# Gated cross-attention layer followed by a top-two mixture of experts

A Trainium2 kernel in Tile, and a series of changes to it. Each change is traced through the code, then its result is given.

The kernel handles 4096 tokens in eight groups of 512: each group runs attention on TensorE, its softmax on ScalarE and VectorE, and a top-two routing step that scatters token numbers and weights into `lists` in DRAM. `tabulate_early` and `tabulate_rest` cut the routed rows into blocks of `SB` = 264 that each belong to one expert; the first `NA` blocks come from the snapshot `lists_a`, taken after six groups are placed. For each block, `load_tokens` reads the list, `gather` fetches token rows by indirect DMA, `turn` transposes them, `load_expert` fetches three weight matrices and `experts` runs three layers. Blocks from number `NF` on run inside `tc.Switch`, whose case is chosen by a count read from `extra`. Semaphores are generated from accesses to tiles, slots are reused when a tile's accessors are done, and `tc.manual_schedule` keeps the named engines in the order of the code.

## The inputs

The reference program's inputs, by name, type and shape:

~~~text
x: float32 [16, 256, 512]
ctx_1024: float32 [16, 256, 512]
g_xattn: float32 [1]
g_ffn: float32 [1]
L0_xattn_Wq: float32 [512, 512]
L0_xattn_Wkv: float32 [512, 1024]
L0_ffn_gate_w: float32 [512, 8]
L0_ffn_gate_b: float32 [8]
L0_ffn_w1: float32 [8, 512, 512]
L0_ffn_b1: float32 [8, 512]
L0_ffn_w2: float32 [8, 512, 512]
L0_ffn_b2: float32 [8, 512]
L0_ffn_w3: float32 [8, 512, 512]
L0_ffn_b3: float32 [8, 512]
~~~

## The kernel

This version passes the check below.

~~~python
from contextlib import ExitStack
import concourse.bass as bass
import concourse.tile as tile
from concourse import mybir
from concourse.masks import make_identity
from concourse._compat import with_exitstack
F32 = mybir.dt.float32
I32 = mybir.dt.int32
SP = mybir.EngineType.SP
PE = mybir.EngineType.PE
ACT = mybir.EngineType.Activation
DVE = mybir.EngineType.DVE
POOL = mybir.EngineType.Pool
AF = mybir.ActivationFunctionType
ALU = mybir.AluOpType
AX = mybir.AxisListType
PSUM = bass.MemoryType.PSUM
DRAM = bass.MemoryType.DRAM
P = 128
LN_EPS = 1e-5
@with_exitstack
def flamingo_gated_layer(
    ctx: ExitStack,
    tc: tile.TileContext,
    x: bass.AP,
    x_t: bass.AP,
    context_t: bass.AP,
    g_xattn: bass.AP,
    g_ffn: bass.AP,
    wq_t: bass.AP,
    wk_t: bass.AP,
    wv: bass.AP,
    gate_w: bass.AP,
    gate_b: bass.AP,
    w1: bass.AP,
    w2: bass.AP,
    w3: bass.AP,
    b_all: bass.AP,
    out: bass.AP,
):
    nc = tc.nc
    B, S, D = x.shape
    E = gate_w.shape[1]
    NT = B * S
    NC = D // P
    G = 512
    NG = NT // G
    TG = G // P
    BG = G // S
    ST = S // P
    NTT = NT // P
    SB = 264
    SQ = P // 4
    SBT = -(-SB // SQ)
    SL = SBT * SQ
    K = 2
    NF = -(-NT * K // SB)
    NB = (NT * K + E * (SB - 1)) // SB
    NS = -(-NT // SB)
    NA = 7
    GA = NG - 2
    assert GA * G * K >= NA * SB + E * (SB - 1)
    CAP = NT + SB
    ZROW = E * CAP
    ROWS = -(-(ZROW + SL) // P) * P
    x_f = x.flatten_outer_dims()
    x_ct = x_t.rearrange("(c p) n -> p c n", p=P)
    c_ct = context_t.rearrange("(c p) n -> p c n", p=P)
    o_f = out.flatten_outer_dims()
    const = ctx.enter_context(tc.tile_pool(name="const", bufs=1))
    resid = ctx.enter_context(tc.tile_pool(name="resid", bufs=1))
    stat = ctx.enter_context(tc.tile_pool(name="stat", bufs=3))
    dram = ctx.enter_context(tc.tile_pool(name="dram", bufs=1, space=DRAM))
    xg = [resid.tile([P, TG, D], F32, tag=f"x{g}", name=f"x{g}") for g in range(NG)]
    def load_value(src, low, high, why, behind=None):
        loads, values = nc.values_load_multi_w_load_instructions(
            src, engines=[SP], min_val=low, max_val=high,
            skip_runtime_bounds_check_because=why, bass_reorder=False,
        )
        if behind is not None:
            for ins in loads:
                tc.add_manual_dep(
                    ins.ins, behind.ins.name,
                    mybir.DependencyInfo(
                        mybir.DependencyClass.NoSync, mybir.DependencyReason.DATA
                    ),
                    reason="registers are few",
                )
        return values[0]
    def load_on_all(src, low, high, why):
        _, values = nc.values_load_multi_w_load_instructions(
            src, engines=[PE, DVE, ACT, POOL, SP], min_val=low, max_val=high,
            skip_runtime_bounds_check_because=why, bass_reorder=False,
        )
        return values[0]
    def load_x(g):
        nc.sync.dma_start(
            xg[g], x_f[g * G : (g + 1) * G, :].rearrange("(t p) d -> p t d", p=P)
        )
    ident = const.tile([P, P], F32, name="ident")
    make_identity(nc, ident)
    neg_half = const.tile([P, TG], F32, name="neg_half")
    nc.gpsimd.memset(neg_half, -0.5)
    rank = const.tile([P, 1, E], F32, name="rank")
    for e in range(E):
        nc.gpsimd.memset(rank[:, :, e : e + 1], float(E - e))
    ones = const.tile([P, P], F32, name="ones")
    nc.gpsimd.memset(ones, 1.0)
    before = const.tile([P, P], F32, name="before")
    nc.gpsimd.affine_select(
        out=before, in_=ones, pattern=[[1, P]], compare_op=ALU.is_gt, fill=0.0,
        base=0, channel_multiplier=-1,
    )
    head = const.tile([P, E], F32, name="head")
    first = const.tile([P, E], F32, name="first")
    nc.gpsimd.iota(
        first, [[CAP, E]], base=0, channel_multiplier=0, allow_small_or_imprecise_dtypes=True
    )
    nc.vector.tensor_copy(head, first)
    g_raw = const.tile([P, 2], F32, name="g_raw")
    nc.scalar.dma_start(g_raw[:, 0:1], g_xattn.partition_broadcast(P))
    nc.scalar.dma_start(g_raw[:, 1:2], g_ffn.partition_broadcast(P))
    gate = const.tile([P, 2], F32, name="gate")
    nc.scalar.activation(gate, g_raw, AF.Tanh)
    EP = P // TG
    gw = const.tile([P, NC, EP], F32, name="gw")
    nc.gpsimd.memset(gw, 0.0)
    nc.scalar.dma_start(gw[:, :, :E], gate_w.rearrange("(c p) e -> p c e", p=P))
    gb = const.tile([BG * EP, 1], F32, name="gb")
    nc.gpsimd.memset(gb, 0.0)
    for b in range(BG):
        nc.scalar.dma_start(gb[b * EP : b * EP + E, :], gate_b.unsqueeze(1))
    picked = const.tile([P, NTT, EP], F32, name="picked")
    nc.gpsimd.memset(picked, 0.0)
    pickedT = const.tile([P, NG, P], F32, name="pickedT")
    vpart = const.tile([P, NC, NB], F32, name="vpart")
    pairs = const.tile([P, NTT, K, 2], I32, name="pairs")
    nc.gpsimd.iota(
        pairs[:, :, :, 0], [[P, NTT], [0, K]], base=0, channel_multiplier=1,
    )
    tokens = dram.tile([NT + 1, D], F32, name="tokens")
    lists = dram.tile([ROWS, 2], I32, name="lists")
    lists_a = dram.tile([ROWS, 2], I32, name="lists_a")
    def norms(g, tag):
        mv = stat.tile([P, TG, 2], F32, tag=f"mv{tag}", name="mv")
        for t in range(TG):
            st = stat.tile([P, 6], F32, tag="bn", name="bn")
            nc.vector.bn_stats(st, xg[g][:, t, :])
            nc.vector.bn_aggr(mv[:, t, :], st)
        return mv
    def deviations(mv, tag, times=1.0):
        veps = stat.tile([P, TG], F32, tag="veps", name="veps")
        nc.vector.tensor_scalar(veps, mv[:, :, 1], LN_EPS, times, ALU.add, ALU.mult)
        rstd = stat.tile([P, TG], F32, tag=f"rstd{tag}", name="rstd")
        nc.gpsimd.tensor_tensor(rstd, veps, neg_half, ALU.pow)
        return rstd
    gat = ctx.enter_context(tc.tile_pool(name="gat", bufs=1))
    tabs = ctx.enter_context(tc.tile_pool(name="tabs", bufs=1))
    none = gat.tile([P, ROWS // P, 2], I32, tag="xq", name="none")
    nc.gpsimd.memset(none[:, :, 0], NT)
    nc.gpsimd.memset(none[:, :, 1], 0)
    zeros = gat.tile([1, D], F32, tag="xnT", name="zeros")
    nc.gpsimd.memset(zeros, 0.0)
    def clear_lists():
        nc.sync.dma_start(lists.rearrange("(p r) k -> p r k", p=P), none)
        nc.sync.dma_start(tokens[NT:, :], zeros)
    rows1 = ctx.enter_context(tc.tile_pool(name="rows1", bufs=2))
    ps_t = ctx.enter_context(tc.tile_pool(name="ps_t", bufs=2, space=PSUM))
    def normalise(s):
        for t in range(TG):
            xn = gat.tile([P, D], F32, tag="xn", name="xn", bufs=5)
            nc.vector.tensor_scalar(
                xn, xg[s.g][:, t, :], s.mv[:, t, 0:1], s.rstd[:, t : t + 1],
                ALU.subtract, ALU.mult,
            )
            n0 = s.g * G + t * P
            nc.sync.dma_start(tokens[n0 : n0 + P, :], xn)
        s.xq = gat.tile([P, G // SQ, P], F32, tag="xq", name="xq")
        mine = tokens[s.g * G : (s.g + 1) * G, :]
        for q in range(4):
            nc.sync.dma_start(
                s.xq[q * SQ : (q + 1) * SQ],
                mine[:, q * P : (q + 1) * P].rearrange("(t p) d -> p t d", p=SQ),
            )
    def turn_rows(s):
        s.xnT = gat.tile([P, NC, G], F32, tag="xnT", name="xnT")
        turn_quarters(s.xnT, s.xq)
    def turn_quarters(out, quarters):
        nc.vector.transpose(
            out.rearrange("p c (t b) -> p t c b", b=SQ),
            quarters.rearrange("p t (c a) -> p t c a", a=SQ),
        )
    def logits(s):
        lp = ps_t.tile([P, S], F32, tag="pt", name="pt")
        for c in range(NC):
            for b in range(BG):
                nc.tensor.matmul(
                    lp[b * EP : (b + 1) * EP, :], gw[:, c, :],
                    s.xnT[:, c, b * S : (b + 1) * S],
                    start=(c == 0), stop=(c == NC - 1),
                )
        n = BG * EP
        pr = gat.tile([n, S], F32, tag="pr", name="pr")
        nc.scalar.activation(pr, lp[:n, :], AF.Identity, bias=gb)
        nmax = stat.tile([n, 1], F32, tag="gmax", name="gmax")
        nc.vector.tensor_reduce(nmax, pr, AX.X, ALU.max, negate=True)
        tot = stat.tile([n, 1], F32, tag="gtot", name="gtot")
        nc.scalar.activation(pr, pr, AF.Exp, bias=nmax, accum_out=tot)
        inv = stat.tile([n, 1], F32, tag="ginv", name="ginv")
        nc.vector.reciprocal(inv, tot)
        nc.vector.tensor_scalar(pr, pr, inv, None, ALU.mult)
        s.pr = pr
    def choose(s):
        pt = ps_t.tile([P, ST, BG, EP], F32, tag="pt", name="pt")
        n = BG * EP
        for t in range(ST):
            nc.tensor.transpose(
                pt[:, t].rearrange("p b e -> p (b e)"), s.pr[:, t * P : (t + 1) * P],
                ident[:n, :n],
            )
        probs = stat.tile([P, TG, E], F32, tag="probs", name="probs")
        nc.vector.tensor_copy(
            probs.rearrange("p (b t) e -> p t b e", b=BG), pt[:, :, :, :E]
        )
        shape = [P, TG, E]
        rank_bc = rank.broadcast_to(shape)
        left, s.hots = probs, []
        mine = pairs[:, s.g * TG : (s.g + 1) * TG, :, :].bitcast(F32)
        for i in range(K):
            top = mine[:, :, i, 1:2]
            nc.vector.tensor_reduce(top, left, AX.X, ALU.max)
            key = stat.tile(shape, F32, tag="key", name="key")
            nc.vector.tensor_tensor(key, left, top.broadcast_to(shape), ALU.is_equal)
            nc.vector.tensor_tensor(key, key, rank_bc, ALU.mult)
            best = stat.tile([P, TG, 1], F32, tag="best", name="best")
            nc.vector.tensor_reduce(best, key, AX.X, ALU.max)
            hot = stat.tile(shape, F32, tag=f"hot{i}", name=f"hot{i}")
            nc.vector.tensor_tensor(hot, rank_bc, best.broadcast_to(shape), ALU.is_equal)
            s.hots.append(hot)
            if i + 1 < K:
                left = stat.tile(shape, F32, tag="left", name="left")
                nc.vector.scalar_tensor_tensor(left, hot, -2.0, probs, ALU.mult, ALU.add)
        both = picked[:, s.g * TG : (s.g + 1) * TG, :E]
        nc.vector.tensor_tensor(both, s.hots[0], s.hots[1], ALU.add)
    def place(s):
        both = picked[:, s.g * TG : (s.g + 1) * TG, :]
        cps = ps_t.tile([P, 2, TG, E], F32, tag="pt", name="pt")
        nc.tensor.matmul(cps[:, 0], before, both[:, :, :E], start=True, stop=True)
        nc.tensor.matmul(cps[:, 1], ones, both[:, :, :E], start=True, stop=True)
        tps = ps_t.tile([P, P], F32, tag="pt", name="pt")
        nc.tensor.transpose(tps, both.rearrange("p t e -> p (t e)"), ident)
        slot = stat.tile([P, TG, E], F32, tag="slot", name="slot")
        for t in range(TG):
            nc.vector.tensor_tensor(slot[:, t, :], cps[:, 0, t, :], head, ALU.add)
            nc.vector.tensor_tensor(head, cps[:, 1, t, :], head, ALU.add)
        for i in range(K):
            nc.vector.tensor_tensor(s.hots[i], s.hots[i], slot, ALU.mult)
            row = stat.tile([P, TG, 1], F32, tag=f"row{i}", name=f"row{i}")
            nc.vector.tensor_reduce(row, s.hots[i], AX.X, ALU.add)
            idx = stat.tile([P, TG], I32, tag=f"idx{i}", name=f"idx{i}")
            nc.vector.tensor_copy(idx, row.rearrange("p t o -> p (t o)"))
            for t in range(TG):
                at = bass.IndirectOffsetOnAxis(ap=idx[:, t : t + 1], axis=0)
                ins = nc.gpsimd.indirect_dma_start(
                    out=lists, out_offset=at, in_=pairs[:, s.g * TG + t, i, :], in_offset=None
                )
                apart("lists", ins)
        nc.scalar.copy(pickedT[:, s.g, :], tps)
    def apart(group, ins):
        tc.declare_no_dep(ins.ins, group=group, reason="the rows are different")
        tc.add_to_no_dep_group(group, ins.ins)
    steps = tabs.tile([P, 1, NS], F32, name="steps")
    nc.gpsimd.iota(
        steps, [[0, 1], [SB, NS]], base=0, channel_multiplier=0,
        allow_small_or_imprecise_dtypes=True,
    )
    number = tabs.tile([P, NB, 1], F32, name="number")
    nc.gpsimd.iota(
        number, [[1, NB], [0, 1]], base=0, channel_multiplier=0,
        allow_small_or_imprecise_dtypes=True,
    )
    own = tabs.tile([P, NB, E], F32, name="own")
    table = tabs.tile([1, 2, NB], I32, name="table")
    def tabulate(begin, b0, n, whole):
        size = tabs.tile([P, E, 1], F32, tag="size", name="size")
        nc.vector.tensor_tensor(size, head.unsqueeze(2), begin.unsqueeze(2), ALU.subtract)
        if whole:
            nc.vector.tensor_scalar(size, size, float(1 - SB), None, ALU.add)
        shape = [P, E, NS]
        more = tabs.tile(shape, F32, tag="more", name="more")
        nc.vector.tensor_tensor(
            more, size.broadcast_to(shape), steps.broadcast_to(shape), ALU.is_gt
        )
        blocks = tabs.tile([P, E, 1], F32, tag="blocks", name="blocks")
        nc.vector.tensor_reduce(blocks, more, AX.X, ALU.add)
        until = tabs.tile([P, E + 1], F32, tag="until", name="until")
        nc.vector.memset(until, 0.0)
        for e in range(E):
            nc.vector.tensor_tensor(
                until[:, e + 1 : e + 2], until[:, e : e + 1], blocks[:, e, :], ALU.add
            )
        past = tabs.tile([P, NB, E + 1], F32, tag="past", name="past")[:, :n, :]
        shape = [P, n, E + 1]
        nc.vector.tensor_tensor(
            past, number[:, :n, :].broadcast_to(shape),
            until.unsqueeze(1).broadcast_to(shape), ALU.is_ge,
        )
        mine = own[:, b0 : b0 + n, :]
        nc.vector.tensor_tensor(mine, past[:, :, :E], past[:, :, 1:], ALU.subtract)
        shape = [P, n, E]
        base = tabs.tile([P, 1, E], F32, tag="base", name="base")
        nc.vector.scalar_tensor_tensor(
            base[:, 0, :], until[:, :E], -float(SB), begin, ALU.mult, ALU.add
        )
        nc.vector.tensor_scalar(base, base, -float(ZROW), None, ALU.add)
        at = tabs.tile([P, NB, E], F32, tag="at", name="at")[:, :n, :]
        nc.vector.scalar_tensor_tensor(
            at, number[:, :n, :].broadcast_to(shape), float(SB), base.broadcast_to(shape),
            ALU.mult, ALU.add,
        )
        nc.vector.tensor_tensor(at, at, mine, ALU.mult)
        place = tabs.tile([P, 2, NB, 1], F32, tag="place", name="place")[:, :, :n, :]
        nc.vector.tensor_reduce(place[:, 0], at, AX.X, ALU.add)
        nc.vector.tensor_scalar(place[:, 0], place[:, 0], float(ZROW), None, ALU.add)
        nc.vector.scalar_tensor_tensor(
            at, rank.broadcast_to(shape), -1.0, mine, ALU.mult, ALU.mult
        )
        nc.vector.tensor_reduce(place[:, 1], at, AX.X, ALU.add)
        nc.vector.tensor_scalar(
            place[:, 1], place[:, 1], float(E), float(E - 1), ALU.add, ALU.min
        )
        nc.vector.tensor_copy(
            table[:, :, b0 : b0 + n], place[:1].rearrange("p k b o -> p k (b o)")
        )
        return until
    def tabulate_early():
        tabulate(first, 0, NA, True)
    def tabulate_rest():
        taken = tabs.tile([P, E, 1], F32, name="taken")
        nc.vector.tensor_reduce(
            taken, own[:, :NA, :].rearrange("p b e -> p e b"), AX.X, ALU.add
        )
        begin = tabs.tile([P, E], F32, name="begin")
        nc.vector.scalar_tensor_tensor(
            begin, taken.rearrange("p e o -> p (e o)"), float(SB), first, ALU.mult, ALU.add
        )
        until = tabulate(begin, NA, NB - NA, False)
        extra = tabs.tile([1, 1], I32, name="extra")
        nc.vector.tensor_scalar(extra, until[:1, E:], -float(NF - NA), None, ALU.add)
        return extra
    issued = []
    def load_start(b):
        behind = issued[-1] if issued else None
        return load_value(
            table[:, 0, b : b + 1], 0, ZROW, "an entry of a list, or ZROW", behind
        )
    def load_tokens(b):
        r = load_start(b)
        who = tabs.tile([SQ, SBT, 2], I32, tag="who", name="who", bufs=4)
        src = lists_a if b < NA else lists
        ins = nc.sync.dma_start(
            who, src[bass.ds(r, SL), :].rearrange("(t p) k -> p t k", p=SQ)
        )
        issued.append(ins)
        return who
    def gather(b, who):
        def keep(ins):
            if b < NA:
                tc.keep_in_program_order(ins)
        at = tabs.tile([P, SBT], I32, tag="quarter", name="quarter", bufs=2)
        for q in range(4):
            keep(nc.gpsimd.tensor_scalar(
                at[q * SQ : (q + 1) * SQ, :], who[:, :, 0], 4.0, float(q), ALU.mult, ALU.add
            ))
        if b < NA:
            keep(nc.gpsimd.tensor_scalar(at, at, 4.0 * GA * G - 1, None, ALU.min))
        rows = rows1.tile([P, SBT, P], F32, tag="xr", name="xr")
        src = (tokens[: GA * G, :] if b < NA else tokens).rearrange("n (q d) -> (n q) d", q=4)
        for t in range(SBT):
            keep(nc.gpsimd.indirect_dma_start(
                out=rows[:, t, :], out_offset=None, in_=src,
                in_offset=bass.IndirectOffsetOnAxis(ap=at[:, t : t + 1], axis=0),
            ))
        return rows
    def turn(rows):
        xT = rows1.tile([P, NC, SL], F32, tag="xT", name="xT")
        turn_quarters(xT, rows)
        return xT
    def load_expert(b):
        behind = issued[-1] if issued else None
        e = load_value(
            table[:, 1, b : b + 1], 0, E - 1, "clamped to the last expert", behind
        )
        ws = []
        bias = tabs.tile([P, 3 * NC], F32, tag="bias", name="bias", bufs=3)
        nc.sync.dma_start(bias, b_all[bass.ds(e, 1)].rearrange("o p c -> p (o c)"))
        for w in (w1, w2, w3):
            t = wide_tile("w_e")
            ins = nc.sync.dma_start(
                t, w[bass.ds(e, 1)].rearrange("o (c p) f -> p (o c) f", p=P)
            )
            ws.append(t)
        issued.append(ins)
        return ws, bias
    held, weights = {}, {}
    wide = ctx.enter_context(tc.tile_pool(name="wide", bufs=6))
    def wide_tile(name):
        return wide.tile([P, NC, D], F32, tag="wide", name=name)
    with (
        tc.tile_pool(name="acts", bufs=1) as acts,
        tc.tile_pool(name="work", bufs=2) as work,
        tc.tile_pool(name="ps_m", bufs=4, space=PSUM) as ps_m,
        tc.tile_pool(name="ps_s", bufs=2, space=PSUM) as ps_s,
    ):
        xTs, ctxTs = [wide_tile("xT0"), None], [wide_tile("ctxT0"), None]
        m_sb, xTs[1] = wide_tile("m_sb"), wide_tile("xT1")
        qT, ctxTs[1] = wide_tile("qT"), wide_tile("ctxT1")
        wq_sb, wk_sb = xTs[1], qT
        wv_sb = acts.tile([P, NC, D], F32, name="wv_sb")
        def weight(src):
            return src.rearrange("(c p) o -> p c o", p=P)
        def projections():
            for c in range(NC):
                nc.sync.dma_start(wq_sb[:, c, :], weight(wq_t)[:, c, :])
                nc.sync.dma_start(wk_sb[:, c, :], weight(wk_t)[:, c, :])
        def inputs(g):
            xT = xTs[g % 2]
            nc.sync.dma_start(xT, x_ct[:, :, g * G : (g + 1) * G])
            ctxT = ctxTs[g % 2]
            nc.sync.dma_start(ctxT, c_ct[:, :, g * G : (g + 1) * G])
            load_x(g)
            return xT, ctxT
        def merge():
            pss = [ps_m.tile([P, D], F32, tag="mm", name="mm") for _ in range(NC)]
            for c in range(NC):
                mean = stat.tile([P, 1], F32, tag="wmean", name="wmean")
                nc.vector.tensor_reduce(mean, wq_sb[:, c, :], AX.X, ALU.add)
                nc.vector.tensor_scalar(mean, mean, 1.0 / D, None, ALU.mult)
                nc.vector.tensor_scalar(
                    wq_sb[:, c, :], wq_sb[:, c, :], mean, None, ALU.subtract
                )
                for dc in range(NC):
                    nc.tensor.matmul(
                        pss[dc], wq_sb[:, c, dc * P : (dc + 1) * P], wk_sb[:, c, :],
                        start=(c == 0), stop=(c == NC - 1),
                    )
            for dc in range(NC):
                nc.scalar.copy(m_sb[:, dc, :], pss[dc])
        exps_out = [
            [dram.tile([S, S], F32, name=f"exps{i}{b}") for b in range(BG)] for i in range(2)
        ]
        class Group:
            pass
        def begin(g):
            s = Group()
            s.g = g
            s.xT, s.ctxT = inputs(g)
            return s
        def scales(s):
            s.scale = deviations(norms(s.g, "a"), "a", float(D))
        def query(s, oc):
            ps = ps_m.tile([P, G], F32, tag="mm", name="mm")
            for c in range(NC):
                nc.tensor.matmul(
                    ps, m_sb[:, c, oc * P : (oc + 1) * P], s.xT[:, c, :],
                    start=(c == 0), stop=(c == NC - 1),
                )
            nc.scalar.copy(qT[:, oc, :], ps)
        def scores(s, b):
            if b == 0:
                s.exps, s.coefs = [], []
            sc = ps_s.tile([P, ST, S], F32, tag="sc", name="sc")
            for t in range(ST):
                q0 = b * S + t * P
                for c in range(NC):
                    nc.tensor.matmul(
                        sc[:, t, :], qT[:, c, q0 : q0 + P],
                        s.ctxT[:, c, b * S : (b + 1) * S],
                        start=(c == 0), stop=(c == NC - 1),
                    )
            nmax = stat.tile([P, ST], F32, tag="nmax", name="nmax")
            nc.vector.tensor_reduce(nmax, sc, AX.X, ALU.max, negate=True)
            nbias = stat.tile([P, ST], F32, tag="nbias", name="nbias")
            own = s.scale[:, b * ST : (b + 1) * ST]
            nc.vector.tensor_tensor(nbias, nmax, own, ALU.mult)
            ex = work.tile([P, ST, S], F32, tag="ex", name="ex")
            tot = stat.tile([P, ST], F32, tag="tot", name="tot")
            for t in range(ST):
                nc.scalar.activation(
                    ex[:, t, :].rearrange("p (q k a) -> p k q a", q=4, a=SQ),
                    sc[:, t, :].rearrange("p (k q a) -> p k q a", q=4, a=SQ), AF.Exp,
                    bias=nbias[:, t : t + 1], scale=own[:, t : t + 1],
                    accum_out=tot[:, t : t + 1],
                )
            s.exps.append(ex)
            s.coefs.append(tot)
        def weigh(s):
            for b in range(BG):
                inv = stat.tile([P, ST], F32, tag="inv", name="inv")
                nc.vector.reciprocal(inv, s.coefs[b])
                coef = stat.tile([P, ST], F32, tag="coef", name="coef")
                nc.vector.tensor_scalar(coef, inv, gate[:, 0:1], None, ALU.mult)
                s.coefs[b] = coef
        def values(s, t):
            if t == 0:
                s.v = acts.tile([P, TG, D], F32, tag="v", name="v")
            ps = ps_m.tile([P, D], F32, tag="mm", name="mm")
            for c in range(NC):
                nc.tensor.matmul(
                    ps, s.ctxT[:, c, t * P : (t + 1) * P], wv_sb[:, c, :],
                    start=(c == 0), stop=(c == NC - 1),
                )
            nc.scalar.copy(s.v[:, t, :], ps)
        def send_exps(s, b):
            if b == 0:
                s.eqs, s.eT = [], []
            away = exps_out[s.g % 2][b]
            nc.sync.dma_start(away.rearrange("(t p) k -> p t k", p=P), s.exps[b])
            eq = work.tile([P, S // SQ, S // 4], F32, tag="eq", name="eq")
            for q in range(4):
                nc.sync.dma_start(
                    eq[q * SQ : (q + 1) * SQ],
                    away[:, q * S // 4 : (q + 1) * S // 4].rearrange("(t p) k -> p t k", p=SQ),
                )
            s.eqs.append(eq)
        def turn_exps(s, b):
            eT = work.tile([P, ST, S], F32, tag="eT", name="eT")
            turn_quarters(eT, s.eqs[b])
            s.eT.append(eT)
        def mix(s):
            s.mv = stat.tile([P, TG, 2], F32, tag="mvb", name="mv")
            for t in range(TG):
                b, own = divmod(t, ST)
                ps = ps_m.tile([P, D], F32, tag="mm", name="mm")
                for k in range(ST):
                    nc.tensor.matmul(
                        ps, s.eT[b][:, k, own * P : (own + 1) * P], s.v[:, b * ST + k, :],
                        start=(k == 0), stop=(k == ST - 1),
                    )
                row = xg[s.g][:, t, :]
                nc.vector.scalar_tensor_tensor(
                    row, ps, s.coefs[b][:, own : own + 1], row, ALU.mult, ALU.add
                )
                st = stat.tile([P, 6], F32, tag="bn", name="bn")
                nc.vector.bn_stats(st, row)
                nc.vector.bn_aggr(s.mv[:, t, :], st)
            s.rstd = deviations(s.mv, "b")
        with tc.manual_schedule(engines={PE, ACT, DVE, SP}):
            projections()
            now = begin(0)
            nc.sync.dma_start(wv_sb, weight(wv))
            clear_lists()
            merge()
            scales(now)
            for oc in range(NC):
                query(now, oc)
            last, who, rows = None, {}, {}
            for g in range(NG):
                after = None
                if g + 1 == NG:
                    for b in range(4):
                        who[b] = load_tokens(b)
                    for b in range(2):
                        rows[b] = gather(b, who[b])
                scores(now, 0)
                send_exps(now, 0)
                scores(now, 1)
                send_exps(now, 1)
                if g + 1 < NG:
                    after = begin(g + 1)
                else:
                    weights[0] = load_expert(0)
                if last:
                    logits(last)
                weigh(now)
                values(now, 0)
                values(now, 1)
                if last:
                    choose(last)
                turn_exps(now, 0)
                values(now, 2)
                turn_exps(now, 1)
                if last:
                    place(last)
                if g == GA:
                    nc.sync.dma_start(
                        lists_a.rearrange("(p r) k -> p r k", p=P),
                        lists.rearrange("(p r) k -> p r k", p=P),
                    )
                    tabulate_early()
                values(now, 3)
                if not after:
                    held[0] = turn(rows[0])
                    rows[2] = gather(2, who[2])
                mix(now)
                if not after:
                    break
                normalise(now)
                scales(after)
                turn_rows(now)
                for oc in range(NC):
                    query(after, oc)
                last, now = now, after
    with (
        tc.tile_pool(name="hid", bufs=1) as hid,
        tc.tile_pool(name="rows2", bufs=2) as rows2,
        tc.tile_pool(name="ps_f", bufs=4, space=PSUM) as ps_f,
        tc.tile_pool(name="ps_x", bufs=2, space=PSUM) as ps_x,
    ):
        def load_weights(b):
            r = load_start(b)
            wbc = rows2.tile([P, SB, 2], I32, tag="wbc", name="wbc")
            src = lists_a if b < NA else lists
            ins = nc.sync.dma_start(
                wbc.rearrange("p r k -> p (r k)"),
                src[bass.ds(r, SB), :].rearrange("r k -> (r k)").partition_broadcast(P),
            )
            issued.append(ins)
            return wbc[:, :, 1].bitcast(F32)
        def layer(w_sb, src, put):
            for oc in range(NC):
                ps = ps_f.tile([P, SB], F32, tag="ff", name="ff")
                for c in range(NC):
                    nc.tensor.matmul(
                        ps, w_sb[:, c, oc * P : (oc + 1) * P], src[:, c, :SB],
                        start=(c == 0), stop=(c == NC - 1),
                    )
                put(oc, ps)
        def experts(b, xT, ws, bias, wbc):
            h1 = hid.tile([P, NC, SB], F32, tag="h1", name="h1")
            h2 = hid.tile([P, NC, SB], F32, tag="h2", name="h2")
            def act(i, oc, dst, ps):
                nc.scalar.activation(
                    dst, ps, AF.Relu, bias=bias[:, i * NC + oc : i * NC + oc + 1]
                )
            def put3(oc, ps):
                y = rows2.tile([P, SB], F32, tag="y", name="y", bufs=3)
                act(2, oc, y, ps)
                wy = rows2.tile([P, SB], F32, tag="wy", name="wy", bufs=2)
                nc.vector.scalar_tensor_tensor(
                    wy, y, 1.0, wbc, ALU.mult, ALU.mult, accum_out=vpart[:, oc, b : b + 1],
                )
            layer(ws[0], xT, lambda oc, ps: act(0, oc, h1[:, oc, :], ps))
            yield
            layer(ws[1], h1, lambda oc, ps: act(1, oc, h2[:, oc, :], ps))
            yield
            layer(ws[2], h2, put3)
        def one(b, after):
            wbc = load_weights(b)
            if b + 1 < after:
                weights[b + 1] = load_expert(b + 1)
            if b + 4 < after:
                who[b + 4] = load_tokens(b + 4)
            layers = experts(b, held[b], *weights[b], wbc)
            next(layers)
            yield
            next(layers)
            yield
            if b + 1 < after:
                held[b + 1] = turn(rows[b + 1])
            if b + 3 < after:
                rows[b + 3] = gather(b + 3, who[b + 3])
            for _ in layers:
                pass
        def run(steps):
            for _ in steps:
                pass
        with tc.manual_schedule(engines={PE, ACT, DVE, SP}):
            nc.vector.memset(vpart[:, :, NF:], 0.0)
            block = one(0, NF + 1)
            next(block)
            normalise(now)
            next(block)
            run(block)
            turn_rows(now)
            block = one(1, NF + 1)
            next(block)
            logits(now)
            next(block)
            choose(now)
            run(block)
            place(now)
            extra = tabulate_rest()
        with tc.manual_schedule(engines={PE}):
            for b in range(2, NA):
                run(one(b, NF + 1))
        count = load_on_all(extra, 0, NB - NF, "blocks beyond those of any routing")
        with tc.manual_schedule(engines={PE}):
            for b in range(NA, NF):
                run(one(b, NF + 1))
        for n in tc.Switch(count, NB - NF + 1):
            issued.clear()
            with tc.manual_schedule(engines={PE}):
                for b in range(NF + 1, NF + min(n, 4)):
                    who[b] = load_tokens(b)
                    if b < NF + 3:
                        rows[b] = gather(b, who[b])
                for b in range(NF, NF + n):
                    run(one(b, NF + n))
        rooms = [gat.tile([P, NC * D], F32, tag=tag, name="room") for tag in ("xq", "xnT")]
        used = [0, 0]
        def top(i, *shape):
            n = 1
            for d in shape:
                n *= d
            names = "abcd"[: len(shape)]
            used[i] += n
            return rooms[i][:, used[i] - n : used[i]].rearrange(
                f"p ({' '.join(names)}) -> p {' '.join(names)}", **dict(zip(names, shape))
            )
        def summed(parts, owners):
            n = parts.shape[2]
            shape = [P, NC, E, n]
            by = top(0, *shape[1:])
            nc.vector.tensor_tensor(
                by, parts.unsqueeze(2).broadcast_to(shape),
                owners.rearrange("p b e -> p e b").unsqueeze(1).broadcast_to(shape), ALU.mult,
            )
            total = top(1, NC, E)
            nc.vector.tensor_reduce(total, by, AX.X, ALU.add)
            return total
        most = summed(vpart[:, :, : NF - 1], own[:, : NF - 1, :])
        rest = summed(vpart[:, :, NF - 1 :], own[:, NF - 1 :, :])
        vT = top(1, NC, TG, EP)
        nc.gpsimd.memset(vT, 0.0)
        shape = [P, NC, TG, E]
        nc.vector.tensor_tensor(
            vT[:, :, :, :E], most.unsqueeze(2).broadcast_to(shape),
            rest.unsqueeze(2).broadcast_to(shape), ALU.add,
        )
        vps = ps_x.tile([P, D], F32, tag="px", name="px")
        for c in range(NC):
            nc.tensor.transpose(
                vps[:, c * P : (c + 1) * P], vT[:, c].rearrange("p t e -> p (t e)"), ident
            )
        v_sb = top(1, D)
        nc.vector.tensor_scalar(v_sb, vps, gate[:, 1:2], None, ALU.mult)
        for g in range(NG):
            for t in range(TG):
                pool, tag = ((ps_f, "ff"), (ps_x, "px"), (ps_f, "ff"), (ps_t, "pt"))[t]
                ps = pool.tile(
                    [P, D], F32, tag=tag, name="out_ps"
                )
                strip = slice(t * EP, (t + 1) * EP)
                nc.tensor.matmul(
                    ps, pickedT[strip, g, :], v_sb[strip, :], start=True, stop=True
                )
                row = xg[g][:, t, :]
                if t == TG - 1:
                    add = rows2.tile([P, D], F32, tag="add", name="add", bufs=2)
                    nc.scalar.copy(add, ps)
                    nc.gpsimd.tensor_tensor(row, row, add, ALU.add)
                else:
                    nc.vector.tensor_tensor(row, ps, row, ALU.add)
            queue = nc.scalar if g % 2 else nc.sync
            queue.dma_start(
                o_f[g * G : (g + 1) * G, :].rearrange("(t p) d -> p t d", p=P), xg[g]
            )
_INS = [
    "x", "x_t", "ctx_t", "g_xattn", "g_ffn", "wq_t", "wk_t", "wv",
    "L0_ffn_gate_w", "L0_ffn_gate_b", "L0_ffn_w1", "L0_ffn_w2", "L0_ffn_w3", "b_all",
]
_OUT = (16, 256, 512)
def kernel(**inputs):
    import numpy as _np
    import concourse.bacc as _bacc
    import concourse.tile as _tile
    from concourse.bass_utils import run_bass_kernel_spmd as _run
    b_all = _np.stack([_np.asarray(inputs[f"L0_ffn_b{i}"]) for i in (1, 2, 3)], axis=1)
    b_all = b_all.reshape(b_all.shape[0], 3, -1, P).transpose(0, 3, 1, 2)
    inputs["b_all"] = b_all.reshape(b_all.shape[0], P, -1)
    d = inputs["x"].shape[-1]
    inputs["x_t"] = inputs["x"].reshape(-1, d).T
    inputs["ctx_t"] = inputs["ctx_1024"].reshape(-1, d).T
    inputs["wq_t"] = inputs["L0_xattn_Wq"].T
    inputs["wk_t"] = inputs["L0_xattn_Wkv"][:, :d].T
    inputs["wv"] = inputs["L0_xattn_Wkv"][:, d:]
    w = inputs["L0_ffn_w1"]
    inputs["L0_ffn_w1"] = w.reshape(-1, 4, 4, 32, d).transpose(0, 2, 1, 3, 4).reshape(w.shape)
    w = inputs["L0_ffn_gate_w"]
    inputs["L0_ffn_gate_w"] = w.reshape(4, 4, 32, -1).transpose(1, 0, 2, 3).reshape(w.shape)
    nc = _bacc.Bacc("TRN2", target_bir_lowering=False, num_devices=1)
    arrays, args = {}, []
    for name in _INS:
        a = _np.ascontiguousarray(inputs[name])
        arrays[f"in_{name}"] = a
        args.append(
            nc.dram_tensor(f"in_{name}", a.shape, mybir.dt.from_np(a.dtype), kind="ExternalInput").ap()
        )
    args.append(nc.dram_tensor("out_0", _OUT, F32, kind="ExternalOutput").ap())
    with _tile.TileContext(nc) as tc:
        flamingo_gated_layer(tc, *args)
    r = _run(nc, [arrays], core_ids=[0])
    return r.results[0]["out_0"]
~~~

## The check

Each version is built for the chip and then run in the instruction-level simulator with its race detector on. The run must end, and the outputs must be finite and agree with the reference within bounds. A version can fail by a data race (a PSUM bank conflict among them), a semaphore race, a deadlock, NaN or inf, wrong values, a read of memory that it has not written, or a refusal by the build. The simulator fills memory that was never written with NaN and refuses most reads of bytes that still belong to an earlier tile. Tile gives a tile its slot at its first write; tiles of one tag take their slots in the order in which the code first writes them, while other ready work may be reordered; a deadlock over slots is found when the kernel is built.

## Change 1, to the kernel above

~~~diff
--- before.py
+++ after.py
@@ -57,7 +57,7 @@
     NF = -(-NT * K // SB)
     NB = (NT * K + E * (SB - 1)) // SB
     NS = -(-NT // SB)
-    NA = 7
+    NA = 6
     GA = NG - 2
     assert GA * G * K >= NA * SB + E * (SB - 1)
     CAP = NT + SB
@@ -558,7 +558,7 @@
             for g in range(NG):
                 after = None
                 if g + 1 == NG:
-                    for b in range(4):
+                    for b in range(3):
                         who[b] = load_tokens(b)
                     for b in range(2):
                         rows[b] = gather(b, who[b])
@@ -591,7 +591,6 @@
                 values(now, 3)
                 if not after:
                     held[0] = turn(rows[0])
-                    rows[2] = gather(2, who[2])
                 mix(now)
                 if not after:
                     break
@@ -647,10 +646,12 @@
             layer(ws[2], h2, put3)
         def one(b, after):
             wbc = load_weights(b)
+            if b + 2 < after:
+                rows[b + 2] = gather(b + 2, who[b + 2])
             if b + 1 < after:
                 weights[b + 1] = load_expert(b + 1)
-            if b + 4 < after:
-                who[b + 4] = load_tokens(b + 4)
+            if b + 3 < after:
+                who[b + 3] = load_tokens(b + 3)
             layers = experts(b, held[b], *weights[b], wbc)
             next(layers)
             yield
@@ -658,8 +659,6 @@
             yield
             if b + 1 < after:
                 held[b + 1] = turn(rows[b + 1])
-            if b + 3 < after:
-                rows[b + 3] = gather(b + 3, who[b + 3])
             for _ in layers:
                 pass
         def run(steps):
@@ -691,10 +690,11 @@
         for n in tc.Switch(count, NB - NF + 1):
             issued.clear()
             with tc.manual_schedule(engines={PE}):
-                for b in range(NF + 1, NF + min(n, 4)):
-                    who[b] = load_tokens(b)
-                    if b < NF + 3:
-                        rows[b] = gather(b, who[b])
+                if n > 1:
+                    who[NF + 1] = load_tokens(NF + 1)
+                    rows[NF + 1] = gather(NF + 1, who[NF + 1])
+                if n > 2:
+                    who[NF + 2] = load_tokens(NF + 2)
                 for b in range(NF, NF + n):
                     run(one(b, NF + n))
         rooms = [gat.tile([P, NC * D], F32, tag=tag, name="room") for tag in ("xq", "xnT")]
~~~

The change lowers `NA` from 7 to 6, loads `who` three blocks ahead instead of four, and moves each `gather` to the start of `one`, two blocks ahead. Two things are to be checked: whether every `gather`, in the `tc.Switch` cases too, finds its `who` loaded and an `xr` slot that comes free, and whether blocks from `NA` on read `table` and `lists` only after `tabulate_rest` and `place`.

In group 7, `who[0]` to `who[2]` are loaded, `rows[0]` and `rows[1]` fill both `xr` slots, and `held[0] = turn(rows[0])` reads the first. In `one(b, after)`, `gather(b + 2, who[b + 2])` takes a list loaded in `one(b - 1)`, or in the attention for `b` = 0, and the slot of `rows[b]`, whose only reader, `turn`, is one step earlier.

The main loops pass `NF + 1` = 33, so block 32 is loaded and turned before `tc.Switch`. A case with `n > 1` loads `who[33]` and gathers it; `n > 2` adds `who[34]`, which `one(32)` gathers, and `one(32)` loads `who[35]` for `one(33)`. Every `gather` has its list and a slot.

`one(0)` and `one(1)` reach only `load_tokens(4)`, `gather(3)` and `load_expert(2)`, all below `NA` = 6 and served by `lists_a` and `tabulate_early`. `place(now)` and `tabulate_rest()` follow. Block 6 is first touched by `load_tokens(6)` in `one(3)`, which depends on their writes to `table` and `lists`; `apart` drops only dependencies among scatters.

Verdict: it passes the check.

Result: the version passed the check.

## Change 2, on top of change 1

~~~diff
--- before.py
+++ after.py
@@ -403,9 +403,11 @@
         issued.append(ins)
         return ws, bias
     held, weights = {}, {}
-    wide = ctx.enter_context(tc.tile_pool(name="wide", bufs=6))
+    wide = ctx.enter_context(tc.tile_pool(name="wide", bufs=1))
+    turns = [0]
     def wide_tile(name):
-        return wide.tile([P, NC, D], F32, tag="wide", name=name)
+        turns[0] += 1
+        return wide.tile([P, NC, D], F32, tag=f"wide{turns[0] % 6}", name=name)
     with (
         tc.tile_pool(name="acts", bufs=1) as acts,
         tc.tile_pool(name="work", bufs=2) as work,
@@ -687,8 +689,10 @@
         with tc.manual_schedule(engines={PE}):
             for b in range(NA, NF):
                 run(one(b, NF + 1))
+        turned = turns[0]
         for n in tc.Switch(count, NB - NF + 1):
             issued.clear()
+            turns[0] = turned
             with tc.manual_schedule(engines={PE}):
                 if n > 1:
                     who[NF + 1] = load_tokens(NF + 1)
~~~

The change replaces the six-slot tag of `wide` with six one-slot tags taken in rotation by a counter, `turns`, which each `tc.Switch` case resets to `turned`. Two things are to be checked: whether `load_expert(0)` takes tags whose attention tiles have no reader left, and whether every tag that `load_expert` takes inside a case holds a tile with no reader still to come in that case or a later one.

Six attention calls give `xT0` the tag `wide1`, `ctxT0` `wide2`, `m_sb` `wide3`, `xT1` `wide4`, `qT` `wide5` and `ctxT1` `wide0`. `load_expert(0)` makes calls 7 to 9 and takes `wide1` to `wide3`. Group 7 reads `xT1` and `ctxT1`; `m_sb` was last read by `query(after, oc)` in iteration 6. Those three tags have no reader left.

From there even blocks use `wide1` to `wide3`, odd blocks `wide4`, `wide5` and `wide0`. `weights[32]` is loaded before `tc.Switch`, and `turned` is 6 + 33 * 3 = 105. In case `n` = 3, `load_expert(33)` takes `wide4`, `wide5`, `wide0`, and `load_expert(34)` asks for `wide1`. Its one slot holds the first tile of `weights[32]`, which `one(32, ...)` reads here and again in case 4, present for any `E` of 5 or more since `NB` is then at least 36.

A tile is released after all its accessors, so the slot waits for case 4. Case 4 is a unit behind case 3, and case 3 cannot end until `one(34, ...)` reads the waiting tile. The circle closes at build, although the chip would take a single case.

Verdict: it deadlocks.

Result: the version deadlocked.

~~~text
DeadlockException: Deadlock detected!
Tile w_e_7614 (needed by I-7615, InstDMACopy from kernel.py::399) is waiting for a slot of tag 'wide1' of pool 'wide' (bufs=1); all of that tag's slots are held by w_e_6993.
If the tiles on a line above must be live at the same time, raise bufs= for their tag or give some of them another tag.
  line 795, in kernel: with _tile.TileContext(nc) as tc:
~~~

## Change 3, to the kernel above

~~~diff
--- before.py
+++ after.py
@@ -602,6 +602,7 @@
                     query(after, oc)
                 last, now = now, after
     with (
+        tc.tile_pool(name="wexp", bufs=6) as wexp,
         tc.tile_pool(name="hid", bufs=1) as hid,
         tc.tile_pool(name="rows2", bufs=2) as rows2,
         tc.tile_pool(name="ps_f", bufs=4, space=PSUM) as ps_f,
@@ -617,6 +618,22 @@
             )
             issued.append(ins)
             return wbc[:, :, 1].bitcast(F32)
+        def load_expert(b):
+            behind = issued[-1] if issued else None
+            e = load_value(
+                table[:, 1, b : b + 1], 0, E - 1, "clamped to the last expert", behind
+            )
+            ws = []
+            bias = tabs.tile([P, 3 * NC], F32, tag="bias", name="bias", bufs=3)
+            nc.sync.dma_start(bias, b_all[bass.ds(e, 1)].rearrange("o p c -> p (o c)"))
+            for w in (w1, w2, w3):
+                t = wexp.tile([P, NC, D], F32, tag="w", name="w_e")
+                ins = nc.sync.dma_start(
+                    t, w[bass.ds(e, 1)].rearrange("o (c p) f -> p (o c) f", p=P)
+                )
+                ws.append(t)
+            issued.append(ins)
+            return ws, bias
         def layer(w_sb, src, put):
             for oc in range(NC):
                 ps = ps_f.tile([P, SB], F32, tag="ff", name="ff")
~~~

The change opens a six-slot pool `wexp` for the expert phase and redefines `load_expert` there to draw weight tiles from it, while `wide` stays open. Two things are to be checked: whether `weights[0]`, filled from `wide` by the earlier `load_expert`, is still intact when `one(0)` reads it, and whether `wexp`, `wide` and the other open pools fit together in a partition of SBUF.

The call `weights[0] = load_expert(0)` stands in the last attention group, ahead of the second `def load_expert`, so it draws three tiles of tag `wide`. That pool was entered on `ctx` and outlives the attention `with`. From block 1 on, `one` calls the second definition, which takes its weight tiles from `wexp`. No later tile asks for a `wide` slot, so `weights[0]` is intact when the layers of `one(0)` read it.

A `[P, NC, D]` tile takes 4 * 512 * 4 bytes, 8 KiB per partition. When `wexp` opens, `acts` and `work` are closed. Still open are `resid` with 64 KiB, `wide` with 48, `gat` with 27 (`xq` 8, `xnT` 8, five `xn` 10, `pr` 1) and `rows1` with 18. In `const`, `picked` and `pickedT` take 8 KiB, and `ident`, `ones`, `before`, `gw` and `pairs` 2.5. That is 167.5 KiB before `stat` and `tabs`.

The Trainium skill's page "SBUF — State Buffer" gives about 208 KiB usable per partition. At most 40.5 KiB remain, and `wexp` needs 6 * 8 = 48 KiB, so the pool cannot be placed.

Verdict: the build refuses it.

Result: the version was refused by the build.

~~~text
ValueError: Not enough space for pool "wexp" with 48 kb per partition, max_allocated=0 in MemoryType.SB. There was 29.28125 kb per partition left
  Pool allocated at kernel.py:605
  line 809, in kernel: flamingo_gated_layer(tc, *args)
~~~

## Change 4, on top of change 1

~~~diff
--- before.py
+++ after.py
@@ -412,9 +412,9 @@
         tc.tile_pool(name="ps_m", bufs=4, space=PSUM) as ps_m,
         tc.tile_pool(name="ps_s", bufs=2, space=PSUM) as ps_s,
     ):
-        xTs, ctxTs = [wide_tile("xT0"), None], [wide_tile("ctxT0"), None]
-        m_sb, xTs[1] = wide_tile("m_sb"), wide_tile("xT1")
-        qT, ctxTs[1] = wide_tile("qT"), wide_tile("ctxT1")
+        wide_sb = [wide.tile([P, NC, D], F32, name=f"wide{i}") for i in range(6)]
+        xTs, ctxTs = [wide_sb[0], wide_sb[3]], [wide_sb[5], wide_sb[1]]
+        qT, m_sb = wide_sb[2], wide_sb[4]
         wq_sb, wk_sb = xTs[1], qT
         wv_sb = acts.tile([P, NC, D], F32, name="wv_sb")
         def weight(src):
@@ -568,8 +568,6 @@
                 send_exps(now, 1)
                 if g + 1 < NG:
                     after = begin(g + 1)
-                else:
-                    weights[0] = load_expert(0)
                 if last:
                     logits(last)
                 weigh(now)
@@ -601,6 +599,7 @@
                     query(after, oc)
                 last, now = now, after
     with (
+        tc.tile_pool(name="wexp", bufs=6) as wexp,
         tc.tile_pool(name="hid", bufs=1) as hid,
         tc.tile_pool(name="rows2", bufs=2) as rows2,
         tc.tile_pool(name="ps_f", bufs=4, space=PSUM) as ps_f,
@@ -616,6 +615,22 @@
             )
             issued.append(ins)
             return wbc[:, :, 1].bitcast(F32)
+        def load_expert(b):
+            behind = issued[-1] if issued else None
+            e = load_value(
+                table[:, 1, b : b + 1], 0, E - 1, "clamped to the last expert", behind
+            )
+            ws = []
+            bias = tabs.tile([P, 3 * NC], F32, tag="bias", name="bias", bufs=3)
+            nc.sync.dma_start(bias, b_all[bass.ds(e, 1)].rearrange("o p c -> p (o c)"))
+            for w in (w1, w2, w3):
+                t = wexp.tile([P, NC, D], F32, tag="w", name="w_e")
+                ins = nc.sync.dma_start(
+                    t, w[bass.ds(e, 1)].rearrange("o (c p) f -> p (o c) f", p=P)
+                )
+                ws.append(t)
+            issued.append(ins)
+            return ws, bias
         def layer(w_sb, src, put):
             for oc in range(NC):
                 ps = ps_f.tile([P, SB], F32, tag="ff", name="ff")
@@ -644,6 +659,7 @@
             layer(ws[1], h1, lambda oc, ps: act(1, oc, h2[:, oc, :], ps))
             yield
             layer(ws[2], h2, put3)
+        weights = {}
         def one(b, after):
             wbc = load_weights(b)
             if b + 2 < after:
@@ -665,6 +681,7 @@
             for _ in steps:
                 pass
         with tc.manual_schedule(engines={PE, ACT, DVE, SP}):
+            weights[0] = load_expert(0)
             nc.vector.memset(vpart[:, :, NF:], 0.0)
             block = one(0, NF + 1)
             next(block)
~~~

The change names six fixed attention tiles `wide_sb` in `wide`, adds a pool `wexp` for expert weights, and moves `load_expert(0)` to the start of the expert phase. Two things are to be checked: whether the slots that `wide` reserves for its tags fit in SBUF beside `wexp` and the other open pools, and whether `weights[0]` is loaded from a filled `table` before `experts` first uses it.

Each tile of `wide_sb` is `[P, NC, D]` in `F32`, 8 KiB per partition. The six carry different names and no `tag=`, so they are six tags. The pool is still opened with `bufs=6`, and `bufs` counts slots per tag: 6 * 6 * 8 = 288 KiB. The Trainium skill's page "SBUF — State Buffer" puts a partition at 224 KiB, about 208 of it usable.

Pools opened earlier already hold 64 KiB in `resid`, 27 in `gat`, 18 in `rows1` and at least 10.5 in `const`, which leaves no more than 88.5 KiB. `wide` cannot be placed. `wexp` would ask for 48 KiB more while `wide`, entered on `ctx`, stays open, but it opens later, so `wide` is met first.

For the second place, `tabulate_early` fills column 0 of `table` in iteration 6. `load_expert(0)` is the first statement of the expert schedule, uses the definition that draws from `wexp`, and precedes `one(0, NF + 1)`, whose layers depend on its DMAs. That order is right, but the build stops at the reservation of `wide`.

Verdict: the build refuses it.

Result: the version was refused by the build.

~~~text
ValueError: Not enough space for pool "wide" with 288 kb per partition, max_allocated=0 in MemoryType.SB. There was 77.28125 kb per partition left
  Pool allocated at kernel.py:406
  line 809, in kernel: flamingo_gated_layer(tc, *args)
~~~

## Change 5, on top of change 1

~~~diff
--- before.py
+++ after.py
@@ -386,35 +386,17 @@
         xT = rows1.tile([P, NC, SL], F32, tag="xT", name="xT")
         turn_quarters(xT, rows)
         return xT
-    def load_expert(b):
-        behind = issued[-1] if issued else None
-        e = load_value(
-            table[:, 1, b : b + 1], 0, E - 1, "clamped to the last expert", behind
-        )
-        ws = []
-        bias = tabs.tile([P, 3 * NC], F32, tag="bias", name="bias", bufs=3)
-        nc.sync.dma_start(bias, b_all[bass.ds(e, 1)].rearrange("o p c -> p (o c)"))
-        for w in (w1, w2, w3):
-            t = wide_tile("w_e")
-            ins = nc.sync.dma_start(
-                t, w[bass.ds(e, 1)].rearrange("o (c p) f -> p (o c) f", p=P)
-            )
-            ws.append(t)
-        issued.append(ins)
-        return ws, bias
-    held, weights = {}, {}
-    wide = ctx.enter_context(tc.tile_pool(name="wide", bufs=6))
-    def wide_tile(name):
-        return wide.tile([P, NC, D], F32, tag="wide", name=name)
+    held = {}
     with (
+        tc.tile_pool(name="wide", bufs=1) as wide,
         tc.tile_pool(name="acts", bufs=1) as acts,
         tc.tile_pool(name="work", bufs=2) as work,
         tc.tile_pool(name="ps_m", bufs=4, space=PSUM) as ps_m,
         tc.tile_pool(name="ps_s", bufs=2, space=PSUM) as ps_s,
     ):
-        xTs, ctxTs = [wide_tile("xT0"), None], [wide_tile("ctxT0"), None]
-        m_sb, xTs[1] = wide_tile("m_sb"), wide_tile("xT1")
-        qT, ctxTs[1] = wide_tile("qT"), wide_tile("ctxT1")
+        wide_sb = [wide.tile([P, NC, D], F32, name=f"wide{i}") for i in range(6)]
+        xTs, ctxTs = [wide_sb[0], wide_sb[3]], [wide_sb[5], wide_sb[1]]
+        qT, m_sb = wide_sb[2], wide_sb[4]
         wq_sb, wk_sb = xTs[1], qT
         wv_sb = acts.tile([P, NC, D], F32, name="wv_sb")
         def weight(src):
@@ -568,8 +550,6 @@
                 send_exps(now, 1)
                 if g + 1 < NG:
                     after = begin(g + 1)
-                else:
-                    weights[0] = load_expert(0)
                 if last:
                     logits(last)
                 weigh(now)
@@ -601,6 +581,7 @@
                     query(after, oc)
                 last, now = now, after
     with (
+        tc.tile_pool(name="wexp", bufs=6) as wexp,
         tc.tile_pool(name="hid", bufs=1) as hid,
         tc.tile_pool(name="rows2", bufs=2) as rows2,
         tc.tile_pool(name="ps_f", bufs=4, space=PSUM) as ps_f,
@@ -616,6 +597,22 @@
             )
             issued.append(ins)
             return wbc[:, :, 1].bitcast(F32)
+        def load_expert(b):
+            behind = issued[-1] if issued else None
+            e = load_value(
+                table[:, 1, b : b + 1], 0, E - 1, "clamped to the last expert", behind
+            )
+            ws = []
+            bias = tabs.tile([P, 3 * NC], F32, tag="bias", name="bias", bufs=3)
+            nc.sync.dma_start(bias, b_all[bass.ds(e, 1)].rearrange("o p c -> p (o c)"))
+            for w in (w1, w2, w3):
+                t = wexp.tile([P, NC, D], F32, tag="w", name="w_e")
+                ins = nc.sync.dma_start(
+                    t, w[bass.ds(e, 1)].rearrange("o (c p) f -> p (o c) f", p=P)
+                )
+                ws.append(t)
+            issued.append(ins)
+            return ws, bias
         def layer(w_sb, src, put):
             for oc in range(NC):
                 ps = ps_f.tile([P, SB], F32, tag="ff", name="ff")
@@ -644,6 +641,7 @@
             layer(ws[1], h1, lambda oc, ps: act(1, oc, h2[:, oc, :], ps))
             yield
             layer(ws[2], h2, put3)
+        weights = {}
         def one(b, after):
             wbc = load_weights(b)
             if b + 2 < after:
@@ -665,6 +663,7 @@
             for _ in steps:
                 pass
         with tc.manual_schedule(engines={PE, ACT, DVE, SP}):
+            weights[0] = load_expert(0)
             nc.vector.memset(vpart[:, :, NF:], 0.0)
             block = one(0, NF + 1)
             next(block)
~~~

The change confines `wide` to the attention phase as six fixed tiles, draws expert weights from a new pool `wexp`, and issues `load_expert(0)` at the start of the expert phase. Two things are to be checked: whether `wexp` writes bytes of the closed pools only after their last readers finish, and whether the six `wide_sb` tiles give every attention operand, `wq_sb` and `wk_sb` included, storage free while it is live.

The attention `with` closes `wide`, `acts` and `work` before `wexp` opens, so 48 KiB of weight slots replace 48 KiB of attention tiles. The last readers of the closed pools are in group 7: `scores(now, 1)` reads `qT`, `values(now, 3)` reads `ctxTs[1]`, and `mix(now)` reads `s.v` and `s.eT`. All stand ahead of `load_expert(0)`. By default a pool on the bytes of a released pool waits for all of that pool's users, and `wexp` takes the bytes of `wide`, so the weight DMAs wait for the readers of `qT` and `ctxTs[1]`. No reader needs a later DMA on SP: the last that they need are those of `send_exps(now, 1)`, issued earlier in group 7; the wait ends.

The six tiles have distinct names in a pool with `bufs=1`, so each has its own 8 KiB slot. Indices 0, 3, 5, 1, 2 and 4 are used once each, by `xTs`, `ctxTs`, `qT` and `m_sb`. `wq_sb` is `xTs[1]` and `wk_sb` is `qT`. `merge()` reads both before `query(now, oc)` first writes `qT` and before `begin(1)` writes `xTs[1]`. Later, `begin(g + 1)` refills buffers last read for group `g - 1`, and `query(after, oc)` rewrites `qT` after both `scores`. Tracked accesses to the same tile order every rewrite behind its readers.

Verdict: it passes the check.

Result: the version passed the check.
